# Key-tile staging and semaphore waits in the prepare step, and the vector link count in the output step

A Trainium2 kernel in raw Bass, reviewed for correctness before it was run.

## The reference

~~~python
import numpy as np
import jax
import jax.numpy as jnp
def _softmax(x, axis=-1):
    return jax.nn.softmax(x, axis=axis)
def _gelu(x):
    return jax.nn.gelu(x, approximate=True)
def _silu(x):
    return jax.nn.silu(x)
def _sigmoid(x):
    return jax.nn.sigmoid(x)
def _layernorm(x, axis=-1, eps=1e-05):
    m = jnp.mean(x, axis=axis, keepdims=True)
    v = jnp.var(x, axis=axis, keepdims=True)
    return (x - m) / jnp.sqrt(v + eps)
def _scatter_add(tgt, idx, src, axis=0):
    return tgt.at[idx].add(src)
def _segment_sum(src, seg, n):
    return jax.ops.segment_sum(src, seg, n)
kernel_name = 'mk_gnn_resnorm_d1_gnn_r8_62e729'
def setup_inputs(seed: int=0):
    np.random.seed(seed)
    _w = jnp.asarray
    def _rec_inputs():
        import jax
        import jax.numpy as jnp
        _gk = jax.random.key(seed)
        x = 7.22e-05 + 1 * jax.random.normal(jax.random.fold_in(_gk, 1), (6250, 256), jnp.float32)
        src = jax.random.randint(jax.random.fold_in(_gk, 2), (200000,), 0, 6250, jnp.int32)
        dst = jnp.minimum((6250 * jax.random.uniform(jax.random.fold_in(_gk, 3), (200000,)) ** 2.0).astype(jnp.int32), 49999)
        _o = jnp.argsort(dst, stable=True)
        src = src[_o]
        dst = dst[_o]
        edge_attr_5 = jax.random.uniform(jax.random.fold_in(_gk, 11), (200000, 5), jnp.float32, 0.0, 99.9996)
        node_type_19 = jax.random.randint(jax.random.fold_in(_gk, 13), (6250,), 0, 19, jnp.int32)
        return (x, src, dst, edge_attr_5, node_type_19)
    x, src, dst, edge_attr_5, node_type_19 = _rec_inputs()
    def _L0_gnn_setup():
        import jax, jax.numpy as jnp
        import numpy as np
        N = 4096
        E = 16384
        IN = 256
        OUT = 256
        TD = 32
        H = 4
        T = 19
        PROJ = OUT - 2 * TD
        DK = (OUT - TD) // H
        SQRT_DK = float(np.sqrt(DK))
        LN_EPS = 1e-05
        def time_emb(t, w, b):
            return jnp.cos(jnp.log(t + 1.0)[:, None] * w[None, :] + b[None, :])
        def typed_linear(x, W, b, node_type):
            out = jnp.zeros((x.shape[0], W.shape[2]), x.dtype)
            for t in range(W.shape[0]):
                out = jnp.where((node_type == t)[:, None], x @ W[t] + b[t], out)
            return out
        def seg_softmax(att, idx, n):
            m = jax.ops.segment_max(att, idx, num_segments=n)
            e = jnp.exp(att - m[idx])
            s = jax.ops.segment_sum(e, idx, num_segments=n)
            return e / (s[idx] + 1e-16)
        key = jax.random.key(seed)
        ks = jax.random.split(key, 8)
        x = jax.random.normal(ks[0], (N, IN), jnp.float32)
        node_type = jax.random.randint(ks[1], (N,), 0, T, jnp.int32)
        edge_index = jax.random.randint(ks[2], (2, E), 0, N, jnp.int32)
        times = jax.random.uniform(ks[3], (E, 3), jnp.float32, 0.0, 100.0)
        edge_attr = jnp.concatenate([times, node_type[edge_index[0]][:, None].astype(jnp.float32), node_type[edge_index[1]][:, None].astype(jnp.float32)], axis=1)
        s = 0.02
        Wk = jax.random.normal(ks[4], (T, IN, PROJ), jnp.float32) * s
        Wq = jax.random.normal(ks[5], (T, IN, PROJ), jnp.float32) * s
        Wv = jax.random.normal(ks[6], (T, IN, PROJ), jnp.float32) * s
        bk = jnp.zeros((T, PROJ), jnp.float32)
        bq = jnp.zeros((T, PROJ), jnp.float32)
        bv = jnp.zeros((T, PROJ), jnp.float32)
        Wa = jax.random.normal(ks[7], (T, 2 * OUT, IN), jnp.float32) * s
        ba = jnp.zeros((T, IN), jnp.float32)
        gamma = jnp.ones((T, IN), jnp.float32)
        beta = jnp.zeros((T, IN), jnp.float32)
        w_time = jnp.asarray(1.0 / 10 ** np.linspace(0, 1.5, TD), jnp.float32)
        b_time = jnp.zeros((TD,), jnp.float32)
        return dict(x=x, node_type=node_type, edge_index=edge_index, edge_attr=edge_attr, Wk=Wk, bk=bk, Wq=Wq, bq=bq, Wv=Wv, bv=bv, Wa=Wa, ba=ba, gamma=gamma, beta=beta, w_time=w_time, b_time=b_time)
    _L0_gnn_all = _L0_gnn_setup()
    _L0_gnn_in = {k: v for k, v in _L0_gnn_all.items() if k in ('Wk', 'bk', 'Wq', 'bq', 'Wv', 'bv', 'Wa', 'ba', 'gamma', 'beta', 'w_time', 'b_time')}
    del _L0_gnn_all
    return {'x': x, 'src': src, 'dst': dst, 'edge_attr_5': edge_attr_5, 'node_type_19': node_type_19, 'L0_gnn_Wk': _L0_gnn_in['Wk'], 'L0_gnn_bk': _L0_gnn_in['bk'], 'L0_gnn_Wq': _L0_gnn_in['Wq'], 'L0_gnn_bq': _L0_gnn_in['bq'], 'L0_gnn_Wv': _L0_gnn_in['Wv'], 'L0_gnn_bv': _L0_gnn_in['bv'], 'L0_gnn_Wa': _L0_gnn_in['Wa'], 'L0_gnn_ba': _L0_gnn_in['ba'], 'L0_gnn_gamma': _L0_gnn_in['gamma'], 'L0_gnn_beta': _L0_gnn_in['beta'], 'L0_gnn_w_time': _L0_gnn_in['w_time'], 'L0_gnn_b_time': _L0_gnn_in['b_time']}
def reference(x, src, dst, edge_attr_5, node_type_19, L0_gnn_Wk, L0_gnn_bk, L0_gnn_Wq, L0_gnn_bq, L0_gnn_Wv, L0_gnn_bv, L0_gnn_Wa, L0_gnn_ba, L0_gnn_gamma, L0_gnn_beta, L0_gnn_w_time, L0_gnn_b_time):
    import jax
    import jax.numpy as jnp
    def _L0_gnn_ref(x, node_type, edge_index, edge_attr, Wk, bk, Wq, bq, Wv, bv, Wa, ba, gamma, beta, w_time, b_time):
        import jax, jax.numpy as jnp
        import numpy as np
        N = 4096
        E = 16384
        IN = 256
        OUT = 256
        TD = 32
        H = 4
        T = 19
        PROJ = OUT - 2 * TD
        DK = (OUT - TD) // H
        SQRT_DK = float(np.sqrt(DK))
        LN_EPS = 1e-05
        def time_emb(t, w, b):
            return jnp.cos(jnp.log(t + 1.0)[:, None] * w[None, :] + b[None, :])
        def typed_linear(x, W, b, node_type):
            out = jnp.zeros((x.shape[0], W.shape[2]), x.dtype)
            for t in range(W.shape[0]):
                out = jnp.where((node_type == t)[:, None], x @ W[t] + b[t], out)
            return out
        def seg_softmax(att, idx, n):
            m = jax.ops.segment_max(att, idx, num_segments=n)
            e = jnp.exp(att - m[idx])
            s = jax.ops.segment_sum(e, idx, num_segments=n)
            return e / (s[idx] + 1e-16)
        row, col = (edge_index[0], edge_index[1])
        n = x.shape[0]
        K = typed_linear(x, Wk, bk, node_type)
        Q = typed_linear(x, Wq, bq, node_type)
        V = typed_linear(x, Wv, bv, node_type)
        e0 = time_emb(edge_attr[:, 0], w_time, b_time)
        e1 = time_emb(edge_attr[:, 1], w_time, b_time)
        e2 = time_emb(edge_attr[:, 2], w_time, b_time)
        def edge_msgs(Kn, Qn, Vn, ek, eq):
            k = jnp.concatenate([Kn, ek], axis=1).reshape(-1, H, DK)
            q = jnp.concatenate([Qn, eq], axis=1).reshape(-1, H, DK)
            att = jnp.einsum('ehd,ed->eh', k, q.sum(axis=1)) / SQRT_DK
            v = jnp.concatenate([Vn, ek], axis=1).reshape(-1, H, DK)
            return (att, v)
        att, v = edge_msgs(K[row], Q[col], V[row], e1, e2)
        att_i, v_i = edge_msgs(K[col], Q[row], V[col], e2, e1)
        att = seg_softmax(att, col, n)
        att_i = seg_softmax(att_i, row, n)
        res = (v * att[:, :, None]).reshape(-1, H * DK)
        res = jnp.concatenate([res, e0], axis=1)
        res_i = (v_i * att_i[:, :, None]).reshape(-1, H * DK)
        res_i = jnp.concatenate([res_i, e0], axis=1)
        agg = jax.ops.segment_sum(res, col, num_segments=n) + jax.ops.segment_sum(res_i, row, num_segments=n)
        h = jnp.concatenate([agg, agg], axis=1)
        o = typed_linear(h, Wa, ba, node_type)
        y = o + x
        mu = y.mean(axis=-1, keepdims=True)
        var = y.var(axis=-1, keepdims=True)
        yn = (y - mu) / jnp.sqrt(var + LN_EPS)
        return yn * gamma[node_type] + beta[node_type]
    edge_index = jnp.stack([src, dst])
    x = _layernorm(x + _L0_gnn_ref(x, node_type_19, edge_index, edge_attr_5, L0_gnn_Wk, L0_gnn_bk, L0_gnn_Wq, L0_gnn_bq, L0_gnn_Wv, L0_gnn_bv, L0_gnn_Wa, L0_gnn_ba, L0_gnn_gamma, L0_gnn_beta, L0_gnn_w_time, L0_gnn_b_time), axis=-1)
    return x
_drawn_inputs = setup_inputs
def setup_inputs(seed=0):
    import zlib
    import numpy as np
    out = dict(_drawn_inputs(seed))
    spreads = {'L0_gnn_bk': (0.0, 0.8),
     'L0_gnn_bq': (0.0, 0.8),
     'L0_gnn_bv': (0.0, 0.8),
     'L0_gnn_ba': (0.0, 0.8),
     'L0_gnn_gamma': (1.0, 0.2),
     'L0_gnn_beta': (0.0, 0.1),
     'L0_gnn_b_time': (0.0, 0.1)}
    factors = {'L0_gnn_Wk': 8.0, 'L0_gnn_Wq': 8.0, 'L0_gnn_Wv': 8.0}
    for name, (base, spread) in spreads.items():
        noise = np.random.default_rng([zlib.crc32(name.encode()), seed]).standard_normal(out[name].shape)
        drawn = base * np.exp(spread * noise) if base else spread * noise
        out[name] = jnp.asarray(drawn.astype(out[name].dtype))
    for name, factor in factors.items():
        out[name] = (out[name] * factor).astype(out[name].dtype)
    return out
~~~

## The kernel before

This version failed with a semaphore race:

~~~text
SemaphoreRace: Activation (I-2282) waits for semaphore $108 prep0_ko >= 16, which can be met by SP (I-2187) (incremented it to 16) and also by SP (I-2193) (incremented it to 64): on hardware the wait may pass after either.
~~~

Parts that the change does not touch are left out, as marked.

~~~python
import math
from contextlib import ExitStack
import numpy as np
import concourse.bass as bass
from concourse import mybir
F32 = mybir.dt.float32
BF16 = mybir.dt.bfloat16
I32 = mybir.dt.int32
ALU = mybir.AluOpType
ACT = mybir.ActivationFunctionType
AX = mybir.AxisListType.X
P = 128
MAGIC = 12582912.0
LOW = -1.0e38
PAD_LO = 128.0
LN_EPS = 1e-05
class Sizes:
    def __init__(self, x, dst, Wk, Wa, w_time):
        self.N, self.IN = x.shape
        self.E = dst.shape[0]
        self.T, _, self.PROJ = Wk.shape
        self.TD = w_time.shape[0]
# ... lines 23 to 53 left out
class Scope:
# ... lines 55 to 57 left out
    def sb(self, name, shape, dt=F32):
        return self.ctx.enter_context(self.nc.sbuf_tensor(f"{self.tag}_{name}", shape, dt))
    def pb(self, name, shape=(P, 512), dt=F32):
        return self.ctx.enter_context(self.nc.psum_tensor(f"{self.tag}_{name}", list(shape), dt))
    def sem(self, name):
        self.held.append(self.nc.alloc_semaphore(f"{self.tag}_{name}"))
# ... lines 64 to 89 left out
def project(nc, k, S, x, ntype, Wk, bk, Wq, bq, Wv, bv, table):
    H, DK, PROJ, T, KC = S.H, S.DK, S.PROJ, S.T, S.KC
    TAIL = PROJ - (H - 1) * DK
    WN = 2 * PROJ + DK
    with ExitStack() as ctx:
        s = Scope(nc, ctx, "proj")
        W = s.sb("W", [P, KC, T, WN])
        Wqr = s.sb("Wqr", [P, KC, T, PROJ])
        B = s.sb("B", [T, WN])
# ... lines 99 to 139 left out
        def _(dve):
# ... lines 141 to 154 left out
            def tile(rows, n):
# ... lines 156 to 159 left out
                for t in range(T):
                    nc.vector.scalar_tensor_tensor(out=xm[:, t, :, 0:rows], in0=bc(ty[:, 0, 0:rows], 1, KC), scalar=float(t),
                                                   in1=xT[:, :, 0:rows], op0=ALU.is_equal, op1=ALU.mult).then_inc(s_m, 1)
            if full:
                with dve.Fori(0, full) as o:
# ... lines 165 to 186 left out
        def _(act):
            def tile(o, rows, n):
                act.wait_ge(s_xT, n + 1)
                nc.scalar.activation(xT[:, :, 0:rows], pT[:, 0:KC * P].rearrange("p (c n) -> p c n", c=KC)[:, :, 0:rows], ACT.Copy).then_inc(s_xTc, 1)
                act.wait_ge(s_p, n + 1)
                act.wait_ge(s_kv, 16 * n)
                nc.scalar.activation(k.qs[0:rows, bass.ds(o * DK, DK)], pP[0:rows, 2 * PROJ:WN], ACT.Copy)
                nc.scalar.activation(kv[0:rows, :], pP[0:rows, 0:2 * PROJ], ACT.Copy).then_inc(s_pc, 1)
            act.wait_ge(s_wq, 1)
            if full:
# ... lines 197 to 204 left out
def sort_edges(nc, k, S, src, dst, edge_attr, recs):
    CT, CE, REST, SG, NO, NT, REC = S.CT, S.CE, S.REST, S.SG, S.NO, S.NT, S.REC
    NG = CT // SG
# ... lines 208 to 222 left out
def count_owners(nc, k, S, src, dst, edge_attr, recs, raw, own, piece, ea, inval, ramp_hi, oh_lo, oh_hi, tri, sel, base):
    CT, CE, REST, SG, NO, NT, REC = S.CT, S.CE, S.REST, S.SG, S.NO, S.NT, S.REC
    NG = CT // SG
    TC = -(-NT // 4)
    assert TC <= 512
    with ExitStack() as ctx:
# ... lines 229 to 247 left out
        def _(sp):
            sp.wait_ge(s_c, 1)
            for d, a in enumerate((dst, src)):
                sp.dma_start(raw[:, d, 0:CE], a[0:CE * P].rearrange("(p c) -> p c", p=P)).then_inc(s_in, 16)
                if REST:
                    sp.dma_start(raw[0:REST, d, CE:CE + 1], a[CE * P:].unsqueeze(1)).then_inc(s_in, 16)
            sp.wait_ge(s_c, 2)
            sp.dma_start(ea[:, 0:CE, :], edge_attr[0:CE * P, :].rearrange("(p c) f -> p c f", p=P)).then_inc(s_ea, 16)
            if REST:
                sp.dma_start(ea[0:REST, CE, :], edge_attr[CE * P:, :]).then_inc(s_ea, 16)
            sp.wait_ge(s_c, 3)
            for d in range(2):
                r = recs[d].rearrange("(p c) f -> p c f", p=P)
# ... lines 261 to 281 left out
        def _(dve):
            link, _ = chain(dve, s_dve)
            nc.vector.memset(raw[:, :, CE:CT], 100 * P).then_inc(s_c, 1)
            nc.vector.memset(ea[:, CE:CT, :], 0.0).then_inc(s_c, 1)
            link(nc.vector.memset(padrec[:], 0.0))
            nc.vector.memset(padrec[:, :, 3:4], -1.0).then_inc(s_c, 1)
            nc.vector.memset(zero[:], 0.0).then_inc(s_c, 1)
            link(nc.vector.tensor_scalar(st[:, 0, :], k.ramp[:, 0:NO], float(P), None, ALU.mult))
            link(nc.vector.tensor_copy(ramp_hi[:], bc(st[:, 0, :], 2, SG)))
# ... lines 291 to 304 left out
            for d in range(2):
# ... lines 306 to 315 left out
                dve.wait_ge(s_prep, 1)
                nc.vector.tensor_scalar(ge[:], ramp_ti[:], stc[0:NO, d:d + 1], None, ALU.is_ge).then_inc(s_oc, 1)
                dve.wait_ge(s_ot, d + 1)
                for n in range(4):
# ... lines 320 to 323 left out
        def _(pe):
            pe.wait_ge(s_c, 4)
            nc.tensor.matmul(pH[0][:, 0:NO], zero[:], zero[:, 0:NO], start=True, stop=True)
            nc.tensor.matmul(pH[1][:, 0:NO], zero[:], zero[:, 0:NO], start=True, stop=True).then_inc(s_h, 1)
# ... lines 328 to 345 left out
def place_edges(nc, k, S, recs, raw, own, piece, ea, inval, ramp_hi, oh_lo, oh_hi, tri, sel, base):
    CT, SG, NO, NT, REC = S.CT, S.SG, S.NO, S.NT, S.REC
    NG, Q = CT // SG, S.SG // 4
    with ExitStack() as ctx:
# ... lines 350 to 376 left out
        def _(act):
            act.wait_ge(s_addr, 1)
            for d in range(2):
                act.wait_ge(s_cnt[d], 1)
                nc.scalar.activation(cur[:, d, :], pC[d][:, 0:NO], ACT.Copy).then_inc(s_cur[d], 1)
            with act.Fori(0, NG // 2) as i:
                for par in range(2):
# ... lines 384 to 387 left out
                    nc.scalar.activation(own_g[:, par], own[:, :, bass.ds(g * SG, SG)], ACT.Copy)
                    nc.scalar.activation(piece_g[:, par, 0:4 * SG].rearrange("p (d a t) -> p d a t", d=2, a=2), piece[:, :, :, bass.ds(g * SG, SG)], ACT.Copy).then_inc(s_stage, 1)
                    for d in range(2):
                        e = ea[:, bass.ds(g * SG, SG), :]
                        r = rec[:, par, d]
                        nc.scalar.activation(r[:, :, 0:1], e[:, :, 0:1], ACT.Copy)
                        nc.scalar.activation(r[:, :, 1:2], e[:, :, 1 + d:2 + d], ACT.Copy)
                        nc.scalar.activation(r[:, :, 2:3], e[:, :, 2 - d:3 - d], ACT.Copy)
                        nc.scalar.activation(r[:, :, 3:4], own[:, d, bass.ds(g * SG, SG)].unsqueeze(2), ACT.Copy)
                        last = nc.scalar.activation(r[:, :, 4:5].bitcast(I32), raw[:, 1 - d, bass.ds(g * SG, SG)].unsqueeze(2), ACT.Copy)
                    last.then_inc(s_stage, 1)
                    act.wait_ge(s_rowp, g + 1)
                    nc.scalar.activation(rows[:], pT[0:64, 0, :], ACT.Copy).then_inc(s_rows, 1)
                    for q in range(Q):
                        n = Q * g + q
                        act.wait_ge(s_tps, n + 1)
                        nc.scalar.activation(t_lo[:], pT[:], ACT.Copy).then_inc(s_tlo, 1)
                        for t in range(4):
                            for d in range(2):
                                act.wait_ge(s_cnt[d], 4 * n + t + 2)
                                nc.scalar.activation(cur[:, d, :], pC[d][:, 0:NO], ACT.Copy).then_inc(s_cur[d], 1)
        @block.tensor
        def _(pe):
            for d in range(2):
                nc.tensor.matmul(pC[d][:, 0:NO], k.ident[:], base[:, d, :], start=True, stop=True).then_inc(s_cnt[d], 1)
            with pe.Fori(0, NG // 2) as i:
                for par in range(2):
                    g = 2 * i + par
                    pe.wait_ge(s_stage, 2 * g + 1)
                    pe.wait_ge(s_tlo, Q * g)
                    nc.tensor.transpose(pT[:, 0, :], piece_g[:, par, :], k.ident_b[:]).then_inc(s_rowp, 1)
                    pe.wait_ge(s_rows, g + 1)
                    pe.wait_ge(s_oh, g + 1)
                    for q in range(Q):
# ... lines 422 to 428 left out
                        for t in range(4):
                            for d in range(2):
                                last = nc.tensor.transpose(pT[:, 2 * t + d, :], oh_lo[:, par, d, :, 4 * q + t], k.ident_b[:])
                        last.then_inc(s_tps, 1)
                        pe.wait_ge(s_tlo, n + 1)
# ... lines 434 to 443 left out
        def _(dve):
            nc.vector.memset(piece_g[:], 0.0).then_inc(s_addr, 1)
            nc.vector.memset(slot[:], 0.0).then_inc(s_selr, 1)
            PER = 2 * 5
            with dve.Fori(0, NG // 2) as i:
                link, n_link = chain(dve, s_link, i * PER)
                for par in range(2):
                    g = 2 * i + par
# ... lines 452 to 454 left out
                    for q in range(Q):
                        n = Q * g + q
                        for d in range(2):
                            dve.wait_ge(s_b[d], n + 1)
                            for t in range(4):
                                c = 4 * q + t
                                last = nc.vector.scalar_tensor_tensor(
                                    out=junk[:, d, t, :], in0=pB[d][:, t, :], scalar=own_g[:, par, d, c:c + 1], in1=tri[:],
                                    op0=ALU.is_equal, op1=ALU.mult, accum_out=below[:, par, d, c:c + 1])
                            last.then_inc(s_eq[d], 1)
                        dve.wait_ge(s_l, n + 1)
                        nc.vector.tensor_tensor(prod[:, q % 2].rearrange("p (t d) o -> p t d o", d=2),
                                                pL[q % 2][:, 0:8 * NO].rearrange("p (t d o) -> p t d o", t=4, d=2),
                                                oh_hi[:, par, :, :, 4 * q:4 * q + 4].rearrange("p d o t -> p t d o"),
                                                ALU.mult).then_inc(s_selr, 1)
                        dve.wait_ge(s_selr, n + 2)
                        last = nc.vector.tensor_reduce(found[:, par, :, 4 * q:4 * q + 4].rearrange("p d t -> p t d"),
                                                       prod[:, q % 2].rearrange("p (t d) o -> p t d o", d=2), op=ALU.add, axis=AX)
                    link(last)
                    link(nc.vector.tensor_tensor(slot_i[:], below[:, par], found[:, par], ALU.add))
                    nc.vector.tensor_scalar(slot_l[:], slot_i[:], P - 1, None, ALU.bitwise_and)
                    link(nc.vector.tensor_scalar(slot_i[:], slot_i[:], 7, None, ALU.logical_shift_right))
                    link(nc.vector.scalar_tensor_tensor(out=slot[:], in0=slot_l[:], scalar=float(NT), in1=slot_i[:], op0=ALU.mult, op1=ALU.add))
                    dve.wait_ge(s_scat[par], i * (32 * SG))
                    link(nc.vector.tensor_tensor(addr[:, par], slot[:], bc(inval[:, bass.ds(g * SG, SG)], 1, 2), ALU.add))
                    nc.vector.tensor_copy(mark[:, par:par + 1], addr[:, par, 0, 0:1]).then_inc(s_addr, 1)
                assert n_link[0] == PER, n_link
        @block.gpsimd
        def _(pool):
            with pool.Fori(0, NG // 2) as i:
                for par in range(2):
                    pool.wait_ge(s_stage, 4 * i + 2 * par + 2)
                    pool.wait_ge(s_addr, 2 * i + par + 2)
                    pool.sem_inc(s_turn, 1)
                    for d in range(2):
                        for t in range(SG):
                            nc.gpsimd.indirect_dma_start(recs[d], bass.IndirectOffsetOnAxis(addr[:, par, d, t:t + 1], 0),
                                                         rec[:, par, d, t, :], None, bounds_check=P * NT - 1,
                                                         oob_is_err=False).then_inc(s_scat[par], 16)
            for par in range(2):
                pool.wait_ge(s_scat[par], (NG // 2) * 32 * SG)
def gather(nc, k, S, d, rec_d, table, spill, keys, att_d, w_time, b_time):
    NT, G, DK, PROJ, TD, H, REC, VW, ROW, NB = S.NT, S.G, S.DK, S.PROJ, S.TD, S.H, S.REC, S.VW, S.ROW, S.NB
    F3 = 3 * TD
    HF = G // 2 * F3
    QC = DK - TD
    with ExitStack() as ctx:
        s = Scope(nc, ctx, f"gather{d}")
        rec = s.sb("rec", [P, NT, REC])
        lo_i = s.sb("lo_i", [P, NT], I32)
        att = s.sb("att", [P, NB * 32, H])
        blk = s.sb("blk", [G * REC, G * F3])
        wb = s.sb("wb", [1, 2 * TD])
        bq = s.sb("bq", [1, F3])
        key = s.sb("key", [P, NB * 32])
        keyT = s.sb("keyT", [P, 4, P])
        attT = s.sb("attT", [P, 2, 4, P])
        pT = s.pb("pT", [P, 4, P])
        with ExitStack() as ctx2:
            prepare(nc, k, S, Scope(nc, ctx2, f"prep{d}"), d, rec_d, keys, w_time, b_time, rec, lo_i, blk, wb, bq, key, keyT, att, pT)
        with ExitStack() as ctx2:
            scores(nc, k, S, Scope(nc, ctx2, f"score{d}"), d, table, spill, rec, blk, att)
        with ExitStack() as ctx2:
            s3 = Scope(nc, ctx2, f"att{d}")
            s_t, s_c, s_o = s3.sem("t"), s3.sem("c"), s3.sem("o")
            pA = [s3.pb(f"pA{n}", [P, 4, P]) for n in range(2)]
            block = ctx2.enter_context(nc.Block())
            loads = [list(range(b, min(b + 4, NB))) for b in range(0, NB, 4)]
            @block.tensor
            def _(pe):
                for n, bs in enumerate(loads):
                    if n >= 2:
                        pe.wait_ge(s_c, n - 1)
                    for j, b in enumerate(bs):
                        last = nc.tensor.transpose(pA[n % 2][:, j, :], att[:, b * 32:(b + 1) * 32, :].rearrange("p t h -> p (t h)"), k.ident[:])
                    last.then_inc(s_t, 1)
            @block.scalar
            def _(act):
                for n, bs in enumerate(loads):
                    act.wait_ge(s_t, n + 1)
                    if n >= 2:
                        act.wait_ge(s_o, 16 * (n - 1))
                    nc.scalar.activation(attT[:, n % 2, 0:len(bs), :], pA[n % 2][:, 0:len(bs), :], ACT.Copy).then_inc(s_c, 1)
            @block.sync
            def _(sp):
                v = att_d.rearrange("(b t) h e -> (t h) b e", t=32)
                for n, bs in enumerate(loads):
                    sp.wait_ge(s_c, n + 1)
                    if n:
                        sp.wait_ge(s_o, 16 * n)
                    sp.dma_start(v[:, bs[0]:bs[0] + len(bs), :], attT[:, n % 2, 0:len(bs), :]).then_inc(s_o, 16)
                sp.wait_ge(s_o, 16 * len(loads))
def prepare(nc, k, S, s, d, rec_d, keys, w_time, b_time, rec, lo_i, blk, wb, bq, key, keyT, att, pT):
    NT, G, TD, REC, NB = S.NT, S.G, S.TD, S.REC, S.NB
    F3 = 3 * TD
    NK = NB * 32 // P + (NB * 32 % P > 0)
    s_r, s_w, s_dve, s_blk, s_key, s_act, s_t, s_c, s_ko = [s.sem(n) for n in ("r", "w", "dve", "blk", "key", "act", "t", "c", "ko")]
    block = s.ctx.enter_context(nc.Block())
    @block.sync
    def _(sp):
        sp.dma_start(rec[:], rec_d.rearrange("(p c) f -> p c f", p=P)).then_inc(s_r, 16)
        sp.dma_start(wb[:, 0:TD], w_time.unsqueeze(0)).then_inc(s_w, 16)
        sp.dma_start(wb[:, TD:2 * TD], b_time.unsqueeze(0)).then_inc(s_w, 16)
        sp.wait_ge(s_blk, 1)
        for t in range(G):
            for word, col in ((0, 1), (1, 0), (2, 2)):
                sp.dma_start(blk[t * REC + word:t * REC + word + 1, t * F3 + col * TD:t * F3 + (col + 1) * TD], wb[:, 0:TD]).then_inc(s_w, 16)
            sp.dma_start(blk[t * REC + 3:t * REC + 4, t * F3:(t + 1) * F3], bq[:]).then_inc(s_w, 16)
        for n in range(NK):
            w = min(P, NB * 32 - n * P)
            sp.wait_ge(s_c, n + 1)
            sp.dma_start(keys[n * P:n * P + w, :], keyT[0:w, n % 4, :]).then_inc(s_ko, 16)
        sp.wait_ge(s_ko, 16 * NK)
        sp.wait_ge(s_w, 32 + 64 * G)
    @block.vector
    def _(dve):
        link, _ = chain(dve, s_dve)
        link(nc.vector.memset(blk[:], 0.0))
        dve.wait_ge(s_w, 32)
        link(nc.vector.tensor_scalar(wb[:, 0:2 * TD], wb[:, 0:2 * TD], 1.0 / (2 * math.pi), None, ALU.mult))
        nc.vector.tensor_scalar(bq[:].rearrange("p (a b) -> p a b", a=3), bc(wb[:, TD:2 * TD], 1, 3), 0.25, None, ALU.add).then_inc(s_blk, 1)
        link(nc.vector.memset(key[:], -1.0))
        nc.vector.memset(att[:], 0.0)
        dve.wait_ge(s_r, 16)
        link(nc.vector.tensor_copy(key[:, 0:NT], rec[:, :, 3]))
        nc.vector.tensor_scalar(rec[:, :, 3], rec[:, :, 3], 0.0, 1.0, ALU.mult, ALU.add).then_inc(s_key, 1)
        link(nc.vector.tensor_copy(lo_i[:], key[:, 0:NT]))
        link(nc.vector.tensor_scalar(lo_i[:], lo_i[:], P - 1, None, ALU.bitwise_and))
        link(nc.vector.tensor_scalar(keyT[:].rearrange("p a b -> p (a b)")[:, 0:1], key[:, 0:1], 0.0, None, ALU.mult))
        link(nc.vector.tensor_scalar(k.lo[d][:], key[:, 0:NT], 0.0, PAD_LO, ALU.is_lt, ALU.mult))
        link(nc.vector.tensor_tensor(k.lo[d][:], k.lo[d][:], lo_i[:], ALU.add))
    @block.tensor
    def _(pe):
        pe.wait_ge(s_key, 1)
        for n in range(NK):
            w = min(P, NB * 32 - n * P)
            if n:
                pe.wait_ge(s_c, n)
            nc.tensor.transpose(pT[0:w, 0, :], key[:, n * P:n * P + w], k.ident[:]).then_inc(s_t, 1)
    @block.scalar
    def _(act):
        act.wait_ge(s_r, 16)
        act.wait_ge(s_dve, 7)
        nc.scalar.activation(rec[:, :, 0:3], rec[:, :, 0:3], ACT.Ln, bias=1.0).then_inc(s_act, 1)
        for n in range(NK):
            w = min(P, NB * 32 - n * P)
            act.wait_ge(s_t, n + 1)
            if n >= 4:
                act.wait_ge(s_ko, 16 * (n - 3))
            nc.scalar.activation(keyT[0:w, n % 4, :], pT[0:w, 0, :], ACT.Copy).then_inc(s_c, 1)
def scores(nc, k, S, s, d, table, spill, rec, blk, att):
    NT, G, DK, PROJ, TD, H, REC, VW, ROW = S.NT, S.G, S.DK, S.PROJ, S.TD, S.H, S.REC, S.VW, S.ROW
    F3 = 3 * TD
    HG = G // 2
    QC = DK - TD
    NI = NT // (2 * G)
    row = [s.sb(f"row{n}", [P, G, ROW]) for n in range(2)]
    eq = [s.sb(f"eq{n}", [P, G, TD]) for n in range(2)]
    idx = [s.sb(f"idx{n}", [P, G], I32) for n in range(2)]
    logs = [s.sb(f"logs{n}", [P, P]) for n in range(2)]
    logT = [s.sb(f"logT{n}", [G * REC, P]) for n in range(2)]
    turns = s.sb("turns", [P, 2, HG, F3])
    frac = [s.sb(f"frac{n}", [P, G, F3]) for n in range(2)]
    oh = [s.sb(f"oh{n}", [P, P, G], BF16) for n in range(2)]
    ohT = [s.sb(f"ohT{n}", [P, G, P]) for n in range(2)]
    prod = s.sb("prod", [P, G, H, DK])
    pX = s.pb("pX")
    pU = [s.pb(f"pU{n}", [P, HG, F3]) for n in range(2)]
    pO = s.pb("pO", [P, G, P], BF16)
    pQ = [s.pb(f"pQ{n}", [P, G, DK]) for n in range(2)]
    (s_lg, s_lt, s_ltc, s_oh, s_ot, s_otc, s_q, s_att, s_link, s_m, s_init) = [
        s.sem(n) for n in ("lg", "lt", "ltc", "oh", "ot", "otc", "q", "att", "link", "m", "init")]
    s_u, s_tu, s_fr = [[s.sem(f"{n}{h}") for h in range(2)] for n in ("u", "tu", "fr")]
    s_sin = s.sem("sin")
    s_g = [s.sem(f"g{n}") for n in range(2)]
    s_v = [s.sem(f"v{n}") for n in range(2)]
    s_idx = s.sem("idx")
    s_turn = s.sem("turn")
    block = s.ctx.enter_context(nc.Block())
    word4 = rec[:].bitcast(I32)
    @block.gpsimd
    def _(pool):
        with pool.Fori(0, NI) as i:
            for h in range(2):
# ... lines 639 to 642 left out
                for t in range(G):
                    nc.gpsimd.indirect_dma_start(row[h][:, t, 0:2 * PROJ], None, table,
                                                 bass.IndirectOffsetOnAxis(idx[h][:, t:t + 1], 0)).then_inc(s_g[h], 16)
    @block.sync
# ... lines 647 to 657 left out
    def _(act):
        act.wait_ge(s_att, 2)
        with act.Fori(0, NI) as i:
            for h in range(2):
                n = 2 * i + h
                t0 = n * G
                act.wait_ge(s_g[h], 16 * G * i)
                nc.scalar.activation(idx[h][:], word4[:, bass.ds(t0, G), 4], ACT.Copy).then_inc(s_idx, 1)
                act.wait_ge(s_lt, n)
                nc.scalar.activation(logs[h][:, 0:G * REC], rec[:, bass.ds(t0, G), :].rearrange("p t f -> p (t f)"), ACT.Copy).then_inc(s_lg, 1)
                act.wait_ge(s_lt, n + 1)
                nc.scalar.activation(logT[h][:], pX[0:G * REC, 0:P], ACT.Copy).then_inc(s_ltc, 1)
                for u in range(2):
                    act.wait_ge(s_u[u], n + 1)
                    act.wait_ge(s_fr[u], n)
                    nc.scalar.activation(turns[:, u], pU[u][:], ACT.Copy, bias=MAGIC).then_inc(s_tu[u], 1)
                act.wait_ge(s_ot, n + 1)
                act.wait_ge(s_q, n)
                nc.scalar.activation(ohT[h][:], pO[:], ACT.Copy).then_inc(s_otc, 1)
                act.wait_ge(s_fr[1], n + 1)
                act.wait_ge(s_v[h], 32 * i)
# ... lines 679 to 709 left out
    def _(dve):
        nc.vector.memset(logs[0][:], 0.0).then_inc(s_att, 1)
        nc.vector.memset(logs[1][:], 0.0).then_inc(s_att, 1)
        PER = 4
        with dve.Fori(0, NI) as i:
            link, n_link = chain(dve, s_link, i * PER)
            for h in range(2):
                n = 2 * i + h
# ... lines 718 to 733 left out
def softmax(nc, k, S, d, att_d, keys, alpha_d):
    TP, SPn, H, NT2 = S.TP, S.SP, S.H, S.NT2
    C = TP * P
    SCALE = 1.0 / math.sqrt(S.DK)
    with ExitStack() as ctx:
# ... lines 739 to 757 left out
        NIN = 1 + 2 * (SPn > 1)
        @block.sync
        def _(sp):
            kv = keys.rearrange("t e -> (t e)")
            sp.wait_ge(s_k, 1)
            sp.dma_start(key[:, 1:C + 1], kv[0:SPn * C].rearrange("(p c) -> p c", p=SPn)).then_inc(s_in, 16)
            if SPn > 1:
                with nc.allow_non_contiguous_dma(reason="one word of each partition"):
                    sp.dma_start(key[1:SPn, 0:1], kv[0:SPn * C].rearrange("(p c) -> p c", p=SPn)[0:SPn - 1, C - 1:C]).then_inc(s_in, 16)
                    sp.dma_start(key[0:SPn - 1, C + 1:C + 2], kv[0:SPn * C].rearrange("(p c) -> p c", p=SPn)[1:SPn, 0:1]).then_inc(s_in, 16)
            for h in range(H):
                sp.dma_start(a[:, h, :].rearrange("p (t e) -> p t e", e=P),
# ... lines 770 to 782 left out
        def _(pe):
            for f in range(3):
                pe.wait_ge(s_c, f + 1)
                nc.tensor.transpose(pE[0:H, f * P:f * P + SPn], ends[:, f, :], k.ident[0:SPn, 0:SPn]).then_inc(s_t, 1)
            for n in range(4):
                pe.wait_ge(s_c, 4 + n)
                nc.tensor.transpose(pE[0:H, 0:SPn], ends[:, 3, :], k.ident[0:SPn, 0:SPn]).then_inc(s_t, 1)
                pe.wait_ge(s_e, n + 1)
# ... lines 791 to 798 left out
        def _(dve):
            link, _ = chain(dve, s_dve)
            link(nc.vector.memset(zero[:], 0.0))
            link(nc.vector.memset(key[:, 0:1], -2.0))
            nc.vector.memset(key[:, C + 1:C + 2], -2.0).then_inc(s_k, 1)
            dve.wait_ge(s_in, 16 * NIN)
            link(nc.vector.tensor_tensor(run[:], key[:, 1:C + 2], key[:, 0:C + 1], ALU.is_equal))
            link(nc.vector.tensor_scalar(low[:], run[:, 0:C], -LOW, LOW, ALU.mult, ALU.add))
            link(nc.vector.tensor_scalar(stop[:], run[:, 1:C + 1], -1.0, 1.0, ALU.mult, ALU.add))
            for f, src in enumerate((low[:, 0:C], run[:, 0:C], run[:, 1:C + 1])):
                link(nc.vector.tensor_reduce(cin[:, f:f + 1], src, op=ALU.min, axis=AX))
                nc.vector.tensor_copy(ends[:, f, :], cin[:, f:f + 1].broadcast_to([SPn, H])).then_inc(s_c, 1)
                dve.wait_ge(s_t, f + 1)
                link(nc.vector.tensor_copy(keep[:, f, 0:SPn], pE[0:H, f * P:f * P + SPn]))
            dve.wait_ge(s_a, 16 * H)
            def scans(n, back, data0, src, dst, form, first, op0, op1):
# ... lines 815 to 820 left out
                edge = 0 if back else C - 1
                nc.vector.tensor_copy(ends[:, 3, :], dst[:, :, edge]).then_inc(s_c, 1)
                dve.wait_ge(s_t, 4 + n)
                nc.vector.tensor_tensor_scan(at(carry[:, 1:SPn + 1]), at(keep[:, form, 0:SPn]), at(pE[0:H, 0:SPn]), first, op0, op1).then_inc(s_e, 1)
# ... lines 825 to 841 left out
            for h in range(H):
                link(nc.vector.tensor_scalar(v[:, h, :], v[:, h, :], 1e-16, None, ALU.add))
                link(nc.vector.reciprocal(v[:, h, :], v[:, h, :]))
                nc.vector.tensor_tensor(a[:, h, :], a[:, h, :], v[:, h, :], ALU.mult).then_inc(s_o, 1)
def aggregate(nc, k, S, d, spill, alpha_d):
    NT, G, DK, PROJ, TD, H, VW, NB, NT2, OUT = S.NT, S.G, S.DK, S.PROJ, S.TD, S.H, S.VW, S.NB, S.NT2, S.OUT
    NI = NT // (2 * G)
    with ExitStack() as ctx:
        s = Scope(nc, ctx, f"agg{d}")
        al = s.sb("al", [P, NT2, H])
        with ExitStack() as ctx2:
# ... lines 853 to 862 left out
            def _(pe):
                pe.wait_ge(s_i, 16)
                for n, bs in enumerate(loads):
                    if n >= 2:
                        pe.wait_ge(s_c, n - 1)
                    for j, b in enumerate(bs):
                        last = nc.tensor.transpose(pA[n % 2][:, j, :], alT[:, b, :], k.ident[:])
                    last.then_inc(s_t, 1)
            @block.scalar
            def _(act):
                for n, bs in enumerate(loads):
                    act.wait_ge(s_t, n + 1)
                    nc.scalar.activation(al[:, bs[0] * 32:(bs[-1] + 1) * 32, :].rearrange("p t h -> p (t h)"),
                                         pA[n % 2][:, 0:len(bs), :].rearrange("p b e -> p (b e)"), ACT.Copy).then_inc(s_c, 1)
            @block.vector
            def _(dve):
                if d == 0:
                    nc.vector.memset(k.acc[:], 0.0)
        with ExitStack() as ctx2:
# ... lines 882 to 909 left out
            def _(dve):
                nc.vector.memset(mark[:], 0.0).then_inc(s_add, G)
                with dve.Fori(0, NI) as i:
                    for h in range(2):
# ... lines 914 to 921 left out
                        r = row[h][:, :, 0:H * DK].rearrange("p t (h f) -> p t h f", h=H)
                        nc.vector.tensor_tensor(r, r, bc(al[:, bass.ds(t0, G), :], 3, DK), ALU.mult).then_inc(s_w, 1)
                        for t in range(G):
                            if t % 2 == 0:
# ... lines 926 to 929 left out
def output(nc, k, S, x, ntype, Wa, ba, gamma, beta, out):
    T, OUT, IN, KC = S.T, S.OUT, S.IN, S.KC
    OC = OUT // P
    full = S.NO - 1
    with ExitStack() as ctx:
        s = Scope(nc, ctx, "out")
        W = s.sb("W", [P, OC, T, IN])
        W2 = s.sb("W2", [P, T, IN])
        B = s.sb("B", [T, 3, IN])
# ... lines 939 to 947 left out
        sq = s.sb("sq", [P, IN])
        st = s.sb("st", [P, 8])
        pT, pP, pG = s.pb("pT"), s.pb("pP"), s.pb("pG")
        s_w, s_w2, s_id, s_wr, s_x, s_aT, s_aTc, s_m, s_p, s_y, s_o, s_link, s_q, s_sq = [
            s.sem(n) for n in ("w", "w2", "id", "wr", "x", "aT", "aTc", "m", "p", "y", "o", "link", "q", "sq")]
# ... lines 953 to 977 left out
        def _(pe):
            def tile(rows, o):
                pe.wait_ge(s_aTc, o)
                pe.wait_ge(s_y, o)
                for c in range(OC):
                    last = nc.tensor.transpose(pT[:, c * P:(c + 1) * P], k.cur_acc[:, c * P:(c + 1) * P], k.ident[:])
                last.then_inc(s_aT, 1)
                for t in range(T):
# ... lines 986 to 993 left out
                tile(rows, o)
            pe.wait_ge(s_wr, OC)
            if full:
                with pe.Fori(0, full) as o:
                    staged(P, o)
            staged(S.LAST, full)
        @block.scalar
        def _(act):
            def tile(rows, o):
                act.wait_ge(s_aT, o)
                nc.scalar.activation(k.cur_acc[:], k.acc[:, bass.ds(o * OUT, OUT)], ACT.Copy).then_inc(s_q, 1)
                act.wait_ge(s_aT, o + 1)
                act.wait_ge(s_m, o * T)
                nc.scalar.activation(aT[:], pT[:, 0:OC * P].rearrange("p (c n) -> p c n", c=OC), ACT.Copy).then_inc(s_aTc, 1)
                for r in range(2):
                    act.wait_ge(s_sq, 4 * o + 2 * r + 1)
                    nc.scalar.activation(st[0:rows, 5:6], st[0:rows, 4:5], ACT.Sqrt).then_inc(s_sq, 1)
            if full:
                with act.Fori(0, full) as o:
                    tile(P, o)
            tile(S.LAST, full)
        @block.vector
        def _(dve):
            link, _ = chain(dve, s_link)
            dve.wait_ge(s_w, 16 * (OC + 3))
            dve.wait_ge(s_id, 1)
            link(nc.vector.tensor_copy(tid[:], tid_i[:]))
            for c in range(OC):
                dve.wait_ge(s_w2, 16 * (c + 1))
                nc.vector.tensor_tensor(W[:, c], W[:, c], W2[:], ALU.add).then_inc(s_wr, 1)
            PER = 23
            def tile(rows, o):
                link, n_link = chain(dve, s_link, 1 + o * PER)
                dve.wait_ge(s_x, 32 * (o + 1))
                link(nc.vector.tensor_scalar(oneT[:, 0:rows], ty[0:T, 0:rows], tid[:, 0:1], None, ALU.is_equal))
                dve.wait_ge(s_aTc, o + 1)
                for t in range(T):
                    nc.vector.scalar_tensor_tensor(out=am[:, t, :, 0:rows], in0=bc(ty[:, 0:rows], 1, OC), scalar=float(t),
                                                   in1=aT[:, :, 0:rows], op0=ALU.is_equal, op1=ALU.mult).then_inc(s_m, 1)
                dve.wait_ge(s_p, o + 1)
                R = slice(0, rows)
                link(nc.vector.tensor_tensor(y[R, :], xr[R, :], pP[R, 0:IN], ALU.add))
                def normalise(dst_, r):
                    link(nc.vector.tensor_reduce(st[R, 0:1], y[R, :], op=ALU.add, axis=AX))
                    link(nc.vector.tensor_scalar(st[R, 1:2], st[R, 0:1], 1.0 / IN, None, ALU.mult))
                    link(nc.vector.tensor_scalar(y[R, :], y[R, :], st[R, 1:2], None, ALU.subtract))
                    link(nc.vector.tensor_tensor(sq[R, :], y[R, :], y[R, :], ALU.mult))
                    link(nc.vector.tensor_reduce(st[R, 3:4], sq[R, :], op=ALU.add, axis=AX))
                    nc.vector.tensor_scalar(st[R, 4:5], st[R, 3:4], 1.0 / IN, LN_EPS, ALU.mult, ALU.add).then_inc(s_sq, 1)
                    dve.wait_ge(s_sq, 4 * o + 2 * r + 2)
                    link(nc.vector.reciprocal(st[R, 6:7], st[R, 5:6]))
                    return nc.vector.tensor_scalar(dst_[R, :], y[R, :], st[R, 6:7], None, ALU.mult)
                link(normalise(y, 0))
                link(nc.vector.tensor_tensor(y[R, :], y[R, :], pG[R, 0:IN], ALU.mult))
                link(nc.vector.tensor_tensor(y[R, :], y[R, :], pG[R, IN:2 * IN], ALU.add))
                link(nc.vector.tensor_tensor(y[R, :], y[R, :], xr[R, :], ALU.add))
                dve.wait_ge(s_o, 16 * o)
                link(normalise(z, 1))
                nc.vector.tensor_copy(st[R, 7:8], st[R, 6:7]).then_inc(s_y, 1)
                while n_link[0] < PER:
                    link(nc.vector.tensor_copy(st[R, 7:8], st[R, 6:7]))
                assert n_link[0] == PER, n_link
            if full:
                with dve.Fori(0, full) as o:
                    tile(P, o)
            tile(S.LAST, full)
class Kept:
    pass
def gnn_resnorm(nc, x, src, dst, edge_attr_5, node_type_19, Wk, bk, Wq, bq, Wv, bv, Wa, ba, gamma, beta, w_time, b_time, out):
    Scope.held = []
    S = Sizes(x, dst, Wk, Wa, w_time)
    recs = [nc.dram_tensor(f"recs{d}", [P * S.NT, S.REC], F32, kind="Internal").ap() for d in range(2)]
    table = nc.dram_tensor("table", [S.N, 2 * S.PROJ], F32, kind="Internal").ap()
    spill = [nc.dram_tensor(f"spill{d}", [P, S.NT, S.VW], F32, kind="Internal").ap() for d in range(2)]
    keys = [nc.dram_tensor(f"keys{d}", [S.NT2, P], F32, kind="Internal").ap() for d in range(2)]
    att = [nc.dram_tensor(f"att{d}", [S.NT2, S.H, P], F32, kind="Internal").ap() for d in range(2)]
    alpha = [nc.dram_tensor(f"alpha{d}", [S.NT2, S.H, P], F32, kind="Internal").ap() for d in range(2)]
    with ExitStack() as ctx:
        s = Scope(nc, ctx, "kept")
        k = Kept()
        k.ident = s.sb("ident", [P, P])
        k.ident_b = s.sb("ident_b", [P, P], BF16)
        k.ramp_i = s.sb("ramp_i", [P, P], I32)
        k.ramp = s.sb("ramp", [P, P])
        k.ramp16 = s.sb("ramp16", [P, P, S.SG], BF16)
        k.qs = s.sb("qs", [P, S.NO * S.DK])
        k.otile = [s.sb(f"otile{d}", [1, S.NT], I32) for d in range(2)]
        k.lo = [s.sb(f"lo{d}", [P, S.NT], BF16) for d in range(2)]
        constants(nc, k, S)
        project(nc, k, S, x, node_type_19, Wk, bk, Wq, bq, Wv, bv, table)
        sort_edges(nc, k, S, src, dst, edge_attr_5, recs)
        Scope.retire(nc)
        for d in range(2):
            gather(nc, k, S, d, recs[d], table, spill[d], keys[d], att[d], w_time, b_time)
            softmax(nc, k, S, d, att[d], keys[d], alpha[d])
            Scope.retire(nc)
        k.acc = s.sb("acc", [P, S.NO * S.OUT])
# ... lines 1091 to 1096 left out
_INS = ["x", "src", "dst", "edge_attr_5", "node_type_19", "L0_gnn_Wk", "L0_gnn_bk", "L0_gnn_Wq", "L0_gnn_bq", "L0_gnn_Wv",
        "L0_gnn_bv", "L0_gnn_Wa", "L0_gnn_ba", "L0_gnn_gamma", "L0_gnn_beta", "L0_gnn_w_time", "L0_gnn_b_time"]
def kernel(**inputs):
# ... lines 1100 to 1103 left out
    for name in _INS:
        a = np.ascontiguousarray(inputs[name])
        arrays[f"in_{name}"] = a
        args.append(nc.dram_tensor(f"in_{name}", a.shape, mybir.dt.from_np(a.dtype), kind="ExternalInput").ap())
    out = nc.dram_tensor("out_x", inputs["x"].shape, F32, kind="ExternalOutput").ap()
# ... lines 1109 to 1112 left out
~~~

## The change

The prepare step transposes the per-slot owner keys in 128-column chunks and stores them to DRAM. `keyT` now has one slot per chunk, so ScalarE never reuses a slot and no longer waits on the store semaphore `s_ko` in the middle of the stream. A leftover VectorE write to `keyT` goes, and ScalarE waits on `s_key` instead of a link count. In the output step the filler copies that padded the link chain are dropped and `PER` becomes the true count.

~~~diff
--- before.py
+++ after.py
@@ -506,9 +506,9 @@
         blk = s.sb("blk", [G * REC, G * F3])
         wb = s.sb("wb", [1, 2 * TD])
         bq = s.sb("bq", [1, F3])
         key = s.sb("key", [P, NB * 32])
-        keyT = s.sb("keyT", [P, 4, P])
+        keyT = s.sb("keyT", [P, -(-NB * 32 // P), P])
         attT = s.sb("attT", [P, 2, 4, P])
         pT = s.pb("pT", [P, 4, P])
         with ExitStack() as ctx2:
             prepare(nc, k, S, Scope(nc, ctx2, f"prep{d}"), d, rec_d, keys, w_time, b_time, rec, lo_i, blk, wb, bq, key, keyT, att, pT)
@@ -562,9 +562,9 @@
             sp.dma_start(blk[t * REC + 3:t * REC + 4, t * F3:(t + 1) * F3], bq[:]).then_inc(s_w, 16)
         for n in range(NK):
             w = min(P, NB * 32 - n * P)
             sp.wait_ge(s_c, n + 1)
-            sp.dma_start(keys[n * P:n * P + w, :], keyT[0:w, n % 4, :]).then_inc(s_ko, 16)
+            sp.dma_start(keys[n * P:n * P + w, :], keyT[0:w, n, :]).then_inc(s_ko, 16)
         sp.wait_ge(s_ko, 16 * NK)
         sp.wait_ge(s_w, 32 + 64 * G)
     @block.vector
     def _(dve):
@@ -579,9 +579,8 @@
         link(nc.vector.tensor_copy(key[:, 0:NT], rec[:, :, 3]))
         nc.vector.tensor_scalar(rec[:, :, 3], rec[:, :, 3], 0.0, 1.0, ALU.mult, ALU.add).then_inc(s_key, 1)
         link(nc.vector.tensor_copy(lo_i[:], key[:, 0:NT]))
         link(nc.vector.tensor_scalar(lo_i[:], lo_i[:], P - 1, None, ALU.bitwise_and))
-        link(nc.vector.tensor_scalar(keyT[:].rearrange("p a b -> p (a b)")[:, 0:1], key[:, 0:1], 0.0, None, ALU.mult))
         link(nc.vector.tensor_scalar(k.lo[d][:], key[:, 0:NT], 0.0, PAD_LO, ALU.is_lt, ALU.mult))
         link(nc.vector.tensor_tensor(k.lo[d][:], k.lo[d][:], lo_i[:], ALU.add))
     @block.tensor
     def _(pe):
@@ -593,16 +592,14 @@
             nc.tensor.transpose(pT[0:w, 0, :], key[:, n * P:n * P + w], k.ident[:]).then_inc(s_t, 1)
     @block.scalar
     def _(act):
         act.wait_ge(s_r, 16)
-        act.wait_ge(s_dve, 7)
+        act.wait_ge(s_key, 1)
         nc.scalar.activation(rec[:, :, 0:3], rec[:, :, 0:3], ACT.Ln, bias=1.0).then_inc(s_act, 1)
         for n in range(NK):
             w = min(P, NB * 32 - n * P)
             act.wait_ge(s_t, n + 1)
-            if n >= 4:
-                act.wait_ge(s_ko, 16 * (n - 3))
-            nc.scalar.activation(keyT[0:w, n % 4, :], pT[0:w, 0, :], ACT.Copy).then_inc(s_c, 1)
+            nc.scalar.activation(keyT[0:w, n, :], pT[0:w, 0, :], ACT.Copy).then_inc(s_c, 1)
 def scores(nc, k, S, s, d, table, spill, rec, blk, att):
     NT, G, DK, PROJ, TD, H, REC, VW, ROW = S.NT, S.G, S.DK, S.PROJ, S.TD, S.H, S.REC, S.VW, S.ROW
     F3 = 3 * TD
     HG = G // 2
@@ -1020,9 +1017,9 @@
             link(nc.vector.tensor_copy(tid[:], tid_i[:]))
             for c in range(OC):
                 dve.wait_ge(s_w2, 16 * (c + 1))
                 nc.vector.tensor_tensor(W[:, c], W[:, c], W2[:], ALU.add).then_inc(s_wr, 1)
-            PER = 23
+            PER = 19
             def tile(rows, o):
                 link, n_link = chain(dve, s_link, 1 + o * PER)
                 dve.wait_ge(s_x, 32 * (o + 1))
                 link(nc.vector.tensor_scalar(oneT[:, 0:rows], ty[0:T, 0:rows], tid[:, 0:1], None, ALU.is_equal))
@@ -1049,10 +1046,8 @@
                 link(nc.vector.tensor_tensor(y[R, :], y[R, :], xr[R, :], ALU.add))
                 dve.wait_ge(s_o, 16 * o)
                 link(normalise(z, 1))
                 nc.vector.tensor_copy(st[R, 7:8], st[R, 6:7]).then_inc(s_y, 1)
-                while n_link[0] < PER:
-                    link(nc.vector.tensor_copy(st[R, 7:8], st[R, 6:7]))
                 assert n_link[0] == PER, n_link
             if full:
                 with dve.Fori(0, full) as o:
                     tile(P, o)
~~~

## The check

The check is the build for the chip, then a run in the instruction-level simulator with its race detector on. The run must end, and the outputs must be finite and agree with the reference within bounds. The ways it can end:

A. it passes
B. a data race: two accesses to the same memory (SBUF, PSUM or DRAM) that nothing orders, a PSUM bank conflict among them
C. a semaphore race: a wait that different increments can meet, or an increment or clear that is not ordered with a wait and can change what the wait sees
D. deadlock or hang: instructions wait on each other for ever, whether the build finds the cycle, the simulator stops, or the run times out
E. NaN or inf turns up in an output or on the way
F. wrong values: finite, but they differ from the reference by more than the check allows
G. a read of memory that was never written or still holds another tile's data, or an access out of bounds
H. the build refuses the kernel: no space, an operand or instruction that the hardware rules do not allow, or a check of the builder such as low-precision accumulation
I. the chip stops the program with an error

## The review, before the run

The hidden `Sizes` fields are estimated here. `pO` is `[P, G, P]` in BF16 and likely fills one bank, so G is about 8. About 1611 tiles rounded to 2·G gives NT of about 1616, NB = 51 and NK = 13.

**Old fault.** ScalarE waited for `s_ko` at `16 * (n - 3)` with up to four stores in flight on that semaphore. The Trainium skill's DMA page says completion increments of concurrent DMAs mix, so an intermediate count does not identify one DMA. That wait is gone. The only remaining wait is `sp.wait_ge(s_ko, 16 * NK)`, 208 of 208, which needs every store.

**`keyT`.**
- `-(-NB * 32 // P)` parses as `-(((-NB) * 32) // P)`, which is 13 and equals NK. Index `n` stays in range.
- ScalarE writes `keyT[0:w, n, :]` once per slot. SP reads the same range after `sp.wait_ge(s_c, n + 1)`.
- All 128 columns and `w` partitions are written, so the removed VectorE write initialised nothing that is read.
- No slot is reused, so there is no write-after-read hazard.

**`pT`.** It is a single buffer. PE waits `s_c >= n` and ScalarE waits `s_t >= n + 1`. Each semaphore has one producer, so the bank is never shared.

**`rec` and `s_key`.**
- VectorE copies column 3 into `key` under a link, rewrites column 3 and then increments `s_key`.
- ScalarE's `Ln` touches columns 0 to 2 after both `s_r` and `s_key`. No later VectorE instruction in the block reads `rec`.
- The `s_dve >= 7` wait therefore protected nothing else. Eight links remain, and each is consumed only by its own chain.
- No cycle forms, because `s_key` depends only on the `s_r` load and on `s_w >= 32`, whose two loads are issued first.

**`s_w`.** The wait for 32 covers exactly the two loads issued before `s_blk`. The other 4·G stores are issued only after VectorE has passed that wait. The final wait is the total, 32 + 64·G.

**Space.** `keyT` grows from 2 KiB to 6.5 KiB per partition.
- In `gather`, `rec` is about 32 KB, `att` 26 KB, and `key`, `keyT` and `lo_i` about 6.5 KB each. With the small tiles this is about 86 KB.
- `scores` adds about 60 KB and the kept tensors about 36 to 40 KB.
- That is about 180 to 187 KB against roughly 208 KiB usable by the skill's SBUF page. `k.acc` is allocated later.

**Output link count.**
- `oneT` and the first `y` give 2. The first `normalise` gives five links, the reciprocal and the outer link, which is 7. Three `y` operations follow, then a second 7. The sum is 19, so the assertion holds.
- The base `1 + o * PER` matches the one earlier link on `tid`, for loop trips and the last tile alike.
- The fillers ordered nothing. `z` is complete under `link(normalise(z, 1))` before the copy that increments `s_y`.
- `st[R, 6:7]` is not rewritten until many links into the next tile.
- `s_sq` alternates strictly between VectorE and ScalarE, four counts per tile.

**Similar waits after `prepare`.**
- Attention store: `sp.wait_ge(s_o, 16 * n)` precedes store n, so one DMA is in flight and ScalarE's `16 * (n - 1)` has one possible cause.
- Scores: `s_g[h]` waits for the whole batch, 16·G·i, and `idx[h]` gates the next batch. `s_v[h]` is split by parity.
- Softmax: `s_in` at 16·NIN and `s_a` at 16·H look like totals.
- Output: `s_x` at `32 * (o + 1)` is sound if SP loads the next tile only after `s_y`. `xr` and `ty` appear single-buffered, but the SP body is not shown.

**Numerics.** No changed line alters a value. `k.lo` still reaches at most 127 + 128 = 255, exact in BF16.

**Least trust.** This goes to the phases after `prepare`. The earlier run may have stopped at the reported wait, leaving the partly hidden scores, softmax, aggregate and output bodies untested under the detector. A second race or a value error could sit there. The changed lines themselves close on every count.

Chances: A 0.60, B 0.09, C 0.12, D 0.03, E 0.02, F 0.08, G 0.03, H 0.02, I 0.01.

Forecast: A.

## The result

The version passed the check.

## Why

The earlier run decides the main point. The old kernel was stopped at ScalarE's wait on `prep0_ko`, that is `s_ko`, and the new one passes.

**The store wait.** In the old loop ScalarE, at n = 4, waited for `16 * (n - 3)` = 16 before refilling slot 0. By then `s_c` allowed SP to have issued stores 0 to 3. These add 16 each, so store 0 brings the count to 16 and store 3 brings it to 64, the two values in the message. The only wait on `s_ko` left is `sp.wait_ge(s_ko, 16 * NK)`. It needs the increments of all NK stores, so it cannot be met by a mixture of some of them.

**Why that wait may go.** `keyT` now has `-(-NB * 32 // P)` slots. Python takes the minus first, so this is the rounded-up quotient and equals `NK`. ScalarE writes `keyT[0:w, n, :]` once per n, and SP stores the same range after `sp.wait_ge(s_c, n + 1)`. The message shows that the n ≥ 4 branch existed, so `NK` is at least 5. Four slots with the wait dropped would have let ScalarE overwrite a slot that a store was still reading (not run).

**The removed VectorE write and the wait on `s_key`.** These two edits belong together. The write to `keyT` was the seventh link, and `act.wait_ge(s_dve, 7)` ordered it before ScalarE's copies. It comes after the `s_key` increment in VectorE's order. Had it stayed while ScalarE waited only on `s_key`, it would have been unordered against ScalarE's write of slot 0 (not run).

For `rec`, `s_key` suffices. It is raised by the rewrite of column 3, and nothing later in VectorE's body reads `rec`. For `key`, the memset and the copy are both linked before that increment, so PE's transposes read finished data.

**`pT`.** It is one buffer. PE waits `s_c` ≥ n before transpose n, and ScalarE waits `s_t` ≥ n + 1 before its copy. Without `pe.wait_ge(s_c, n)` PE could write the bank while ScalarE reads it (not run).

**`s_w`.** VectorE's wait for 32 is the sum of the two loads issued so far. The `blk` stores use the same semaphore but come after `sp.wait_ge(s_blk, 1)`, which VectorE raises only after its wait. Without that line the stores could help to meet the 32, the same kind of fault as the old one (not run).

**The output link count.** `oneT` and the first `y` give 2 links, each `normalise` with its outer link gives 7, and three `y` operations stand between: 2 + 7 + 3 + 7 = 19. Removing the fillers with `PER = 23` kept would have tripped the assertion. Without the assertion, the base `1 + o * PER` would have run ahead of the real count by 4 per tile. Under the natural reading of `chain`, VectorE would then wait for increments that never come (not run).

**Not settled.** The bodies of `chain`, `Sizes` and several engine programs cannot be read in full here, so the soundness of those parts rests on the pass alone. The two edits were run together, so the output edit has no run of its own. The SBUF margin is an estimate; the build shows only that the larger `keyT` fits.

## On a chip

No run on a chip is shown. The Trainium skill's DMA page (DMA: Bandwidth & Descriptors) says that a DMA's 16 increments arrive piecemeal, one as each engine it uses finishes and, for a DMA issued from SP, any remainder at once from the sequencer. The new `s_ko` wait for the full total is sound under that rule; nothing shown tests any DMA wait on hardware. Agreement within the bounds on silicon stays open.

## The review in hindsight

The forecast was right. The deciding step was to treat the tool's message as a counting fault, several stores in flight on one semaphore, and then to check that the surviving wait asks for the total: "The only remaining wait is `sp.wait_ge(s_ko, 16 * NK)`, 208 of 208, which needs every store." The 208 rests on an estimated NK of 13, but the argument holds for any NK.

Two further checks carried weight. The review asked what the removed `s_dve` wait had protected for `rec` and found it covered by `s_key`; it did not name the `keyT` write as the access that the old wait had ordered. It also counted the 19 links one by one instead of trusting the new constant.

It went on to look for the same pattern in later phases, for instance the attention store, where `sp.wait_ge(s_o, 16 * n)` keeps one store in flight. The doubt it kept, about partly hidden phases that the failed run may not have reached, was reasonable, and the pass answers it for this check. No real flaw stands out.

## What to carry to other kernels

When several DMAs in flight add to one semaphore, check that each wait asks for the sum of all that can have been issued before it passes, that one at most is in flight per semaphore, or that the DMAs a wait does not count are issued only after the counted ones have been waited for. If slot reuse forces an intermediate wait, a slot per trip removes the need for it where SBUF allows.

When a wait is deleted or moved to an earlier signal, list every access the old wait ordered, and confirm that each is gone or is covered by the new one. When instructions are taken out of a counted chain, recount the links per trip, because each later trip's base depends on that number.
